# Giving ten semaphores of the two layers a starting count of one, with the waits on them moved up to match

A Trainium2 kernel in raw Bass, reviewed for correctness before it was run.

## The reference

~~~python
import numpy as np
import jax
import jax.numpy as jnp
def _softmax(x, axis=-1):
    return jax.nn.softmax(x, axis=axis)
def _gelu(x):
    return jax.nn.gelu(x, approximate=True)
def _silu(x):
    return jax.nn.silu(x)
def _sigmoid(x):
    return jax.nn.sigmoid(x)
def _layernorm(x, axis=-1, eps=1e-5):
    m = jnp.mean(x, axis=axis, keepdims=True)
    v = jnp.var(x, axis=axis, keepdims=True)
    return (x - m) / jnp.sqrt(v + eps)
def _scatter_add(tgt, idx, src, axis=0):
    return tgt.at[idx].add(src)
def _segment_sum(src, seg, n):
    return jax.ops.segment_sum(src, seg, n)
kernel_name = 'mk_conv_preact_d2_conv_nhwc192_93ac73'
def setup_inputs(seed: int = 0):
    np.random.seed(seed)
    _w = jnp.asarray
    def _rec_inputs():
        import jax
        import jax.numpy as jnp
        _gk = jax.random.key(seed)
        x = -0.000357 + 1 * jax.random.normal(jax.random.fold_in(_gk, 1), (32, 56, 56, 192), jnp.float32)
        return x
    x = _rec_inputs()
    def _L0_conv_setup():
        import jax, jax.numpy as jnp
        import numpy as np
        WIN = 7
        SHIFT = 3
        HEADS = 6
        def _rel_position_index():
            ch = np.arange(WIN)
            coords = np.stack(np.meshgrid(ch, ch, indexing='ij')).reshape(2, -1)
            rel = coords[:, :, None] - coords[:, None, :]
            rel = rel.transpose(1, 2, 0).copy()
            rel[:, :, 0] += WIN - 1
            rel[:, :, 1] += WIN - 1
            rel[:, :, 0] *= 2 * WIN - 1
            return rel.sum(-1).reshape(-1)
        def _shift_mask(pH, pW):
            m = np.zeros((pH, pW), dtype=np.float32)
            h_slices = ((0, pH - WIN), (pH - WIN, pH - SHIFT), (pH - SHIFT, pH))
            w_slices = ((0, pW - WIN), (pW - WIN, pW - SHIFT), (pW - SHIFT, pW))
            count = 0
            for h0, h1 in h_slices:
                for w0, w1 in w_slices:
                    m[h0:h1, w0:w1] = count
                    count += 1
            nWh, nWw = (pH // WIN, pW // WIN)
            m = m.reshape(nWh, WIN, nWw, WIN).transpose(0, 2, 1, 3).reshape(-1, WIN * WIN)
            diff = m[:, None, :] - m[:, :, None]
            return np.where(diff != 0, np.float32(-100.0), np.float32(0.0))
        REL_INDEX = _rel_position_index()
        key = jax.random.key(seed)
        ks = jax.random.split(key, 6)
        B, H, W, C = (32, 56, 56, 192)
        return {'x': jax.random.normal(ks[0], (B, H, W, C), dtype=jnp.float32), 'qkv_weight': jax.random.normal(ks[1], (3 * C, C), dtype=jnp.float32) * 0.02, 'qkv_bias': jax.random.normal(ks[2], (3 * C,), dtype=jnp.float32) * 0.02, 'proj_weight': jax.random.normal(ks[3], (C, C), dtype=jnp.float32) * 0.02, 'proj_bias': jax.random.normal(ks[4], (C,), dtype=jnp.float32) * 0.02, 'rel_bias_table': jax.random.normal(ks[5], ((2 * WIN - 1) ** 2, HEADS), dtype=jnp.float32) * 0.02}
    _L0_conv_all = _L0_conv_setup()
    _L0_conv_in = {k: v for k, v in _L0_conv_all.items() if k in ('qkv_weight', 'qkv_bias', 'proj_weight', 'proj_bias', 'rel_bias_table', )}
    del _L0_conv_all
    def _L1_conv_setup():
        import jax, jax.numpy as jnp
        import numpy as np
        DIM = 192
        HEADS = 6
        HEAD_DIM = DIM // HEADS
        K = 3
        PAD = 1
        STRIDE = 2
        SCALE = HEAD_DIM ** (-0.5)
        B, H, W = (16, 56, 56)
        key = jax.random.key(seed)
        ks = jax.random.split(key, 6)
        x = jax.random.normal(ks[0], (B, H, W, DIM), jnp.float32)
        Wv = jax.random.normal(ks[1], (DIM, DIM), jnp.float32) * 0.05
        Wa = jax.random.normal(ks[2], (DIM, K ** 4 * HEADS), jnp.float32) * 0.05
        ba = jax.random.normal(ks[3], (K ** 4 * HEADS,), jnp.float32) * 0.01
        Wp = jax.random.normal(ks[4], (DIM, DIM), jnp.float32) * 0.05
        bp = jax.random.normal(ks[5], (DIM,), jnp.float32) * 0.01
        return {'x': x, 'Wv': Wv, 'Wa': Wa, 'ba': ba, 'Wp': Wp, 'bp': bp}
    _L1_conv_all = _L1_conv_setup()
    _L1_conv_in = {k: v for k, v in _L1_conv_all.items() if k in ('Wv', 'Wa', 'ba', 'Wp', 'bp', )}
    del _L1_conv_all
    return {
        "x": x,
        "L0_conv_qkv_weight": _L0_conv_in["qkv_weight"],
        "L0_conv_qkv_bias": _L0_conv_in["qkv_bias"],
        "L0_conv_proj_weight": _L0_conv_in["proj_weight"],
        "L0_conv_proj_bias": _L0_conv_in["proj_bias"],
        "L0_conv_rel_bias_table": _L0_conv_in["rel_bias_table"],
        "L1_conv_Wv": _L1_conv_in["Wv"],
        "L1_conv_Wa": _L1_conv_in["Wa"],
        "L1_conv_ba": _L1_conv_in["ba"],
        "L1_conv_Wp": _L1_conv_in["Wp"],
        "L1_conv_bp": _L1_conv_in["bp"],
    }
def reference(x, L0_conv_qkv_weight, L0_conv_qkv_bias, L0_conv_proj_weight, L0_conv_proj_bias, L0_conv_rel_bias_table, L1_conv_Wv, L1_conv_Wa, L1_conv_ba, L1_conv_Wp, L1_conv_bp):
    import jax
    import jax.numpy as jnp
    def _L0_conv_ref(x, qkv_weight, qkv_bias, proj_weight, proj_bias, rel_bias_table):
        import jax, jax.numpy as jnp
        import numpy as np
        WIN = 7
        SHIFT = 3
        HEADS = 6
        def _rel_position_index():
            ch = np.arange(WIN)
            coords = np.stack(np.meshgrid(ch, ch, indexing='ij')).reshape(2, -1)
            rel = coords[:, :, None] - coords[:, None, :]
            rel = rel.transpose(1, 2, 0).copy()
            rel[:, :, 0] += WIN - 1
            rel[:, :, 1] += WIN - 1
            rel[:, :, 0] *= 2 * WIN - 1
            return rel.sum(-1).reshape(-1)
        def _shift_mask(pH, pW):
            m = np.zeros((pH, pW), dtype=np.float32)
            h_slices = ((0, pH - WIN), (pH - WIN, pH - SHIFT), (pH - SHIFT, pH))
            w_slices = ((0, pW - WIN), (pW - WIN, pW - SHIFT), (pW - SHIFT, pW))
            count = 0
            for h0, h1 in h_slices:
                for w0, w1 in w_slices:
                    m[h0:h1, w0:w1] = count
                    count += 1
            nWh, nWw = (pH // WIN, pW // WIN)
            m = m.reshape(nWh, WIN, nWw, WIN).transpose(0, 2, 1, 3).reshape(-1, WIN * WIN)
            diff = m[:, None, :] - m[:, :, None]
            return np.where(diff != 0, np.float32(-100.0), np.float32(0.0))
        REL_INDEX = _rel_position_index()
        B, H, W, C = x.shape
        head_dim = C // HEADS
        N = WIN * WIN
        pad_b = (WIN - H % WIN) % WIN
        pad_r = (WIN - W % WIN) % WIN
        x = jnp.pad(x, ((0, 0), (0, pad_b), (0, pad_r), (0, 0)))
        pH, pW = (H + pad_b, W + pad_r)
        sh = [SHIFT if WIN < pH else 0, SHIFT if WIN < pW else 0]
        shifted = sh[0] + sh[1] > 0
        if shifted:
            x = jnp.roll(x, (-sh[0], -sh[1]), axis=(1, 2))
        nWh, nWw = (pH // WIN, pW // WIN)
        nW = nWh * nWw
        xw = x.reshape(B, nWh, WIN, nWw, WIN, C).transpose(0, 1, 3, 2, 4, 5).reshape(B * nW, N, C)
        qkv = xw @ qkv_weight.T + qkv_bias
        qkv = qkv.reshape(B * nW, N, 3, HEADS, head_dim).transpose(2, 0, 3, 1, 4)
        q, k, v = (qkv[0], qkv[1], qkv[2])
        q = q * head_dim ** (-0.5)
        attn = jnp.einsum('whnd,whmd->whnm', q, k)
        rel_bias = rel_bias_table[REL_INDEX].reshape(N, N, HEADS).transpose(2, 0, 1)
        attn = attn + rel_bias[None]
        if shifted:
            mask = jnp.asarray(_shift_mask(pH, pW))
            attn = attn.reshape(B, nW, HEADS, N, N) + mask[None, :, None]
            attn = attn.reshape(B * nW, HEADS, N, N)
        attn = jax.nn.softmax(attn, axis=-1)
        out = jnp.einsum('whnm,whmd->whnd', attn, v)
        out = out.transpose(0, 2, 1, 3).reshape(B * nW, N, C)
        out = out @ proj_weight.T + proj_bias
        out = out.reshape(B, nWh, nWw, WIN, WIN, C).transpose(0, 1, 3, 2, 4, 5).reshape(B, pH, pW, C)
        if shifted:
            out = jnp.roll(out, (sh[0], sh[1]), axis=(1, 2))
        return out[:, :H, :W, :]
    def _L1_conv_ref(x, Wv, Wa, ba, Wp, bp):
        import jax, jax.numpy as jnp
        import numpy as np
        DIM = 192
        HEADS = 6
        HEAD_DIM = DIM // HEADS
        K = 3
        PAD = 1
        STRIDE = 2
        SCALE = HEAD_DIM ** (-0.5)
        B, H, W = (16, 56, 56)
        Bn, Hn, Wn, C = x.shape
        h = -(-Hn // STRIDE)
        w = -(-Wn // STRIDE)
        KK = K * K
        v = x @ Wv
        vp = jnp.pad(v, ((0, 0), (PAD, PAD), (PAD, PAD), (0, 0)))
        patches = jnp.stack([vp[:, i:i + STRIDE * h:STRIDE, j:j + STRIDE * w:STRIDE, :] for i in range(K) for j in range(K)], axis=3)
        patches = patches.reshape(Bn, h * w, KK, HEADS, HEAD_DIM)
        pooled = x.reshape(Bn, h, STRIDE, w, STRIDE, C).mean(axis=(2, 4))
        a = pooled.reshape(Bn, h * w, C) @ Wa + ba
        a = a.reshape(Bn, h * w, HEADS, KK, KK) * SCALE
        a = jax.nn.softmax(a, axis=-1)
        out = jnp.einsum('bnhpq,bnqhd->bnphd', a, patches)
        out = out.reshape(Bn, h, w, KK, C)
        acc = jnp.zeros((Bn, Hn + 2 * PAD, Wn + 2 * PAD, C), x.dtype)
        idx = 0
        for i in range(K):
            for j in range(K):
                acc = acc.at[:, i:i + STRIDE * h:STRIDE, j:j + STRIDE * w:STRIDE, :].add(out[:, :, :, idx, :])
                idx += 1
        y = acc[:, PAD:PAD + Hn, PAD:PAD + Wn, :]
        return y @ Wp + bp
    def _gn(v, G=32, eps=1e-5):
        B_, H_, W_, C_ = v.shape
        g = v.reshape(B_, H_, W_, G, C_ // G)
        m = jnp.mean(g, axis=(1, 2, 4), keepdims=True)
        s = jnp.var(g, axis=(1, 2, 4), keepdims=True)
        return ((g - m) / jnp.sqrt(s + eps)).reshape(v.shape)
    def _ln_c(v, eps=1e-6):
        m = jnp.mean(v, axis=-1, keepdims=True)
        s = jnp.var(v, axis=-1, keepdims=True)
        return (v - m) / jnp.sqrt(s + eps)
    def _ln_t(v, eps=1e-5):
        m = jnp.mean(v, axis=-1, keepdims=True)
        s = jnp.var(v, axis=-1, keepdims=True)
        return (v - m) / jnp.sqrt(s + eps)
    def _to_tokens(v):
        B_, H_, W_, C_ = v.shape
        return v.reshape(B_, H_ * W_, C_)
    def _from_tokens(t, like):
        return t.reshape(like.shape)
    x = x + _L0_conv_ref(_gn(x), L0_conv_qkv_weight, L0_conv_qkv_bias, L0_conv_proj_weight, L0_conv_proj_bias, L0_conv_rel_bias_table)
    x = x + _L1_conv_ref(_gn(x), L1_conv_Wv, L1_conv_Wa, L1_conv_ba, L1_conv_Wp, L1_conv_bp)
    return x
_drawn_inputs = setup_inputs
def setup_inputs(seed=0):
    import zlib
    import numpy as np
    out = dict(_drawn_inputs(seed))
    spreads = {}
    factors = {'L0_conv_qkv_weight': 3.592,
     'L0_conv_qkv_bias': 8.0,
     'L0_conv_proj_weight': 3.165,
     'L0_conv_rel_bias_table': 8.0,
     'L1_conv_Wa': 4.302,
     'L1_conv_ba': 64.0,
     'L1_conv_bp': 5.531}
    for name, (base, spread) in spreads.items():
        noise = np.random.default_rng([zlib.crc32(name.encode()), seed]).standard_normal(out[name].shape)
        drawn = base * np.exp(spread * noise) if base else spread * noise
        out[name] = jnp.asarray(drawn.astype(out[name].dtype))
    for name, factor in factors.items():
        out[name] = (out[name] * factor).astype(out[name].dtype)
    return out
~~~

## The kernel before

This version passed the check below.

Parts that the change does not touch are left out, as marked.

~~~python
from contextlib import ExitStack
import numpy as np
import concourse.bass as bass
from concourse import mybir
F32 = mybir.dt.float32
ALU = mybir.AluOpType
ACT = mybir.ActivationFunctionType
AX = mybir.AxisListType
B, H, W, C = 32, 56, 56, 192
HEADS, HD = 6, 32
WIN, SHIFT = 7, 3
NTOK = WIN * WIN
NWIN = H // WIN
ROW = NWIN * NTOK
CH = 96
NC = C // CH
HC = HEADS // NC
GROUPS = 32
GC = C // GROUPS
GN_EPS = 1e-5
PADW = 64
PAIRS = NWIN // 2
QSCALE = HD ** -0.5
LOGIT = HC * NTOK
K = 3
KK = K * K
HN = H // 2
HALF = HN // 2
SX = 32
IP = 32
RAS = 60
PJ = KK * HALF
AH = HC * KK * KK
BN = 6
STAT_STEPS = 16 + 2 + 4 + 3
def at(eng, sem, value):
    if isinstance(value, int) and value <= 0:
        return
    eng.wait_ge(sem, value)
class Stats:
    def __init__(self, sb, sem, tag, psum, gmat, x_row, passed):
        self.bn = sb("bn_" + tag, [CH, NC, NWIN, BN])
        self.mv = sb("mv_" + tag, [CH, NC, 2])
        self.dev = sb("dev_" + tag, [CH, NC])
        self.gmean = sb("gmean_" + tag, [CH, NC])
        self.norm = sb("norm_" + tag, [CH, 2, 2, NC])
        self.var = sb("var_" + tag, [CH, NC])
        self.std = sb("std_" + tag, [CH, NC])
        self.rooted = sem("rooted_" + tag)
        self.passed = passed
        self.step = sem("stat_step_" + tag)
# ... lines 52 to 57 left out
    def aggregate(self, dve, i):
        dve.wait_ge(self.step, i * STAT_STEPS + 16)
        dve.sem_inc(self.passed, 1)
        for c in range(NC):
            dve.bn_aggr(self.mv[:, c, :], self.bn[:, c, :, :].rearrange("p a b -> p (a b)")) \
# ... lines 63 to 98 left out
def window_layer(nc, x_in, x1, w_qkv, b_qk, b_v, w_proj, b_proj, rel, mask, gmat_d, kmask_d, ident_d):
    with ExitStack() as ctx:
        def sb(name, shape):
            return ctx.enter_context(nc.sbuf_tensor(name, shape, F32))
        def sem(name):
            return ctx.enter_context(nc.semaphore(name))
        bank = [ctx.enter_context(nc.psum_tensor(f"l0_bank{i}", [128, 512], F32)) for i in range(8)]
        QK, VB, PT, OB = bank[0:2], bank[2], bank[5:7], bank[7]
# ... lines 107 to 114 left out
        gmat = sb("gmat", [CH, CH])
        kmask = sb("kmask", [CH, HC])
        ident = sb("ident", [128, 128])
        rel_sb = sb("rel_sb", [128, HEADS, NTOK])
# ... lines 119 to 121 left out
        q = sb("q", [CH, 2, NC, NWIN, PADW])
        kbd = sb("kbd", [CH, 2, NC, HC, ROW])
        vbd = sb("vbd", [128, 2, NWIN, 3, 2 * HD])
        logit = sb("logit", [128, PAIRS, HEADS, NTOK])
# ... lines 126 to 139 left out
        v_raw, v_ready = sem("v_raw"), sem("v_ready")
        s_raw, s_biased = sem("s_raw"), sem("s_biased")
        top_ready, centred = sem("top_ready"), sem("centred")
        exp_ready, total_ready, rtotal_ready = sem("exp_ready"), sem("total_ready"), sem("rtotal_ready")
        prob_ready = sem("prob_ready")
        pt_raw, pt_ready = sem("pt_raw"), sem("pt_ready")
        pv_done = sem("pv_done")
        o_raw, o_ready = sem("o_raw"), sem("o_ready")
        proj_raw, res_done = sem("proj_raw"), sem("res_done")
        NCONST = 11
        stats = Stats(sb, sem, "l0", OB[0:CH, :], gmat,
# ... lines 151 to 154 left out
        def act_norm(act, r, i, s):
            at(act, stats.step, (i + 1) * STAT_STEPS)
            at(act, v_raw, 2 * (r - 1))
            for c in range(NC):
                scale, shift = stats.affine_of(i, c)
                act.activation(xn[:, s, c, :, 0:NTOK], x_row(r, c), ACT.Identity, bias=shift,
                               scale=scale).then_inc(xn_ready, 1)
        def pe_qk(pe, r, s, which):
            pe.wait_ge(xn_ready, 2 * (r + 1))
            for c in range(NC):
                if which == 0:
                    at(pe, res_done, 2 * (r - 1))
                else:
                    pe.wait_ge(q_ready, 2 * r + c + 1)
                for kc in range(NC):
                    mm = pe.matmul(QK[c][0:CH, 0:ROW], wqkv[:, kc, which * C + c * CH:which * C + (c + 1) * CH],
                                   xn[:, s, kc, :, 0:NTOK], start=(kc == 0), stop=(kc == NC - 1))
                mm.then_inc(k_raw if which else q_raw, 1)
        def act_q(act, r, s):
            at(act, s_raw, 2 * (r - 1))
            for c in range(NC):
                act.wait_ge(q_raw, 2 * r + c + 1)
                act.activation(q[:, s, c, :, 0:NTOK],
                               QK[c][0:CH, 0:ROW].rearrange("p (w n) -> p w n", n=NTOK), ACT.Identity,
                               bias=bqs[:, c:c + 1], scale=QSCALE).then_inc(q_ready, 1)
        def dve_k(dve, r, s):
            at(dve, s_raw, 2 * (r - 1))
            for c in range(NC):
                dve.wait_ge(k_raw, 2 * r + c + 1)
                dve.scalar_tensor_tensor(
                    out=kbd[:, s, c, :, :],
                    in0=QK[c][0:CH, 0:ROW].unsqueeze(1).broadcast_to([CH, HC, ROW]),
                    scalar=bqk[:, 2 + c:3 + c],
                    in1=kmask[:, :].unsqueeze(2).broadcast_to([CH, HC, ROW]),
                    op0=ALU.add, op1=ALU.mult).then_inc(k_ready, 1)
        def pe_v(pe, r, s):
            for half in range(2):
                at(pe, v_ready, 2 * r + half)
                for p in range(2):
                    for kc in range(NC):
                        mm = pe.matmul(VB[:, p * C:(p + 1) * C],
                                       xn[:, s, kc, 4 * half + 2 * p:4 * half + 2 * p + 2, :]
                                       .rearrange("p w n -> p (w n)"),
                                       wqkv[:, kc, 2 * C:3 * C], start=(kc == 0), stop=(kc == NC - 1))
                mm.then_inc(v_raw, 1)
        def dve_v(dve, r, s):
            at(dve, pv_done, 4 * (r - 1))
            for half in range(2):
                dve.wait_ge(v_raw, 2 * r + half + 1)
                for w in range(2):
                    for odd in range(2):
                        src = VB[64 * w:64 * w + 64, 0:2 * C].rearrange(
                            "p (a h o d) -> p a h o d", a=2, h=3, o=2)[:, :, :, odd, :]
                        dst = vbd[64 * odd:64 * odd + 64, s, 4 * half + w:4 * half + w + 3:2, :,
                                  odd * HD:(odd + 1) * HD]
                        cp = dve.tensor_copy(dst, src)
                cp.then_inc(v_ready, 1)
        def pe_logits(pe, r, s):
            pe.wait_ge(k_ready, 2 * (r + 1))
            for half in range(2):
                at(pe, s_biased, 2 * r + half)
                for p in range(2):
                    for w in range(2):
                        win = 4 * half + 2 * p + w
                        for c in range(NC):
                            mm = pe.matmul(s_ctx[p][64 * w:64 * w + 64, c * LOGIT:(c + 1) * LOGIT],
                                           q[:, s, c, win, :],
                                           kbd[:, s, c, :, win * NTOK:(win + 1) * NTOK],
                                           start=True, stop=True)
                mm.then_inc(s_raw, 1)
        def dve_softmax_top(dve, r, last_row):
            for half in range(2):
                dve.wait_ge(s_raw, 2 * r + half + 1)
                at(dve, exp_ready, r)
                for p in range(2):
                    add = dve.tensor_tensor(
                        logit[:, 2 * half + p, :, :].rearrange("p h m -> p (h m)"),
                        s_ctx[p][:, 0:2 * LOGIT],
                        bias[:, last_row, 2 * half + p, :, :].rearrange("p h m -> p (h m)"), ALU.add)
                add.then_inc(s_biased, 1)
            dve.wait_ge(s_biased, 2 * (r + 1))
            dve.tensor_reduce(top[:, :], logit[:, :, :, :].rearrange("p a h m -> p (a h) m"),
                              AX.X, ALU.max).then_inc(top_ready, 1)
        def pool_centre(pool, r):
            pool.wait_ge(top_ready, r + 1)
            lg = logit[:, :, :, :].rearrange("p a h m -> p (a h) m")
            pool.tensor_tensor(lg, lg, top[:, :].unsqueeze(2).broadcast_to([128, PAIRS * HEADS, NTOK]),
                               ALU.subtract).then_inc(centred, 1)
        def act_exp(act, r, s):
            act.wait_ge(centred, r + 1)
            at(act, pt_raw, 4 * (r - 1))
            act.activation(prob[:, s, :, :, 0:NTOK].rearrange("p a h m -> p (a h) m"),
                           logit[:, :, :, :].rearrange("p a h m -> p (a h) m"), ACT.Exp) \
                .then_inc(exp_ready, 1)
        def dve_total(dve, r, s):
            dve.wait_ge(exp_ready, r + 1)
            at(dve, prob_ready, r)
            dve.tensor_reduce(total[:, :], prob[:, s, :, :, 0:NTOK].rearrange("p a h m -> p (a h) m"),
                              AX.X, ALU.add).then_inc(total_ready, 1)
            dve.wait_ge(total_ready, r + 1)
            dve.reciprocal(rtotal[:, :], total[:, :]).then_inc(rtotal_ready, 1)
        def pool_scale(pool, r, s):
            pool.wait_ge(rtotal_ready, r + 1)
            pr = prob[:, s, :, :, 0:NTOK].rearrange("p a h m -> p (a h) m")
            pool.tensor_tensor(pr, pr, rtotal[:, :].unsqueeze(2).broadcast_to([128, PAIRS * HEADS, NTOK]),
                               ALU.mult).then_inc(prob_ready, 1)
        def pe_attend(pe, r, s):
            pe.wait_ge(prob_ready, r + 1)
            def turn(p):
                at(pe, pt_ready, 4 * r + max(p - 1, 0))
                for hp in range(3):
                    mm = pe.transpose(PT[p % 2][:, hp * 128:(hp + 1) * 128],
                                      prob[:, s, p, 2 * hp:2 * hp + 2, :].rearrange("p h m -> p (h m)"),
                                      ident[:, :])
                mm.then_inc(pt_raw, 1)
            def attend(p):
                pe.wait_ge(pt_ready, 4 * r + p + 1)
                if p % 2 == 0:
                    at(pe, o_ready, 2 * r + p // 2)
                    if p == 0:
                        pe.wait_ge(v_ready, 2 * (r + 1))
                for w in range(2):
                    col = (2 * (p % 2) + w) * NTOK
                    for hp in range(3):
                        rows = 64 * (hp % 2)
                        cols = col + (hp // 2) * (ROW // 2)
                        mm = pe.matmul(OB[rows:rows + 64, cols:cols + NTOK], vbd[:, s, 2 * p + w, hp, :],
                                       pt[:, p % 2, hp, 64 * w:64 * w + NTOK], start=True, stop=True)
                mm.then_inc(pv_done, 1)
            turn(0)
            for p in range(PAIRS):
                if p + 1 < PAIRS:
                    turn(p + 1)
                attend(p)
        def act_attend(act, r, s):
            for p in range(PAIRS):
                act.wait_ge(pt_raw, 4 * r + p + 1)
                at(act, pv_done, 4 * r + max(p - 1, 0))
                act.activation(pt[:, p % 2, :, :].rearrange("p h n -> p (h n)"), PT[p % 2][:, 0:384],
                               ACT.Copy).then_inc(pt_ready, 1)
                if p % 2 == 1:
                    half = p // 2
                    act.wait_ge(pv_done, 4 * r + p + 1)
                    lo, hi = half * (ROW // 2), (half + 1) * (ROW // 2)
                    act.activation(o[:, s, 0, lo:hi], OB[:, 0:ROW // 2], ACT.Identity, bias=bv[:, 0:1])
                    act.activation(o[0:64, s, 1, lo:hi], OB[0:64, ROW // 2:ROW], ACT.Identity,
                                   bias=bv[0:64, 1:2]).then_inc(o_ready, 1)
        def pe_proj(pe, r, s, k_after):
            pe.wait_ge(o_ready, 2 * (r + 1))
            for c in range(NC):
                if k_after:
                    pe.wait_ge(k_ready, 2 * (r + 1) + c + 1)
                else:
                    pe.wait_ge(res_done, 2 * r)
                pe.matmul(QK[c][0:CH, 0:ROW], wp_sb[:, 0, c * CH:(c + 1) * CH], o[:, s, 0, :],
                          start=True, stop=False)
                pe.matmul(QK[c][0:CH, 0:ROW], wp_sb[0:64, 1, c * CH:(c + 1) * CH], o[0:64, s, 1, :],
                          start=False, stop=True).then_inc(proj_raw, 1)
        def dve_residual(dve, r):
            for c in range(NC):
                dve.wait_ge(proj_raw, 2 * r + c + 1)
                row = x[:, bass.ds(r % (2 * NWIN), 1), c, :].rearrange("p a n -> p (a n)")
                dve.scalar_tensor_tensor(out=row, in0=QK[c][0:CH, 0:ROW], scalar=bp[:, c:c + 1], in1=row,
                                         op0=ALU.add, op1=ALU.add).then_inc(res_done, 1)
        def pe_front(pe, r, s):
            pe_qk(pe, r, s, 0)
# ... lines 321 to 329 left out
        @block.sync
        def _(sp):
            for src, dst in ((w_qkv, wqkv[:, :, :]), (w_proj[0:128, :], wp_sb[:, 0, :]),
                             (w_proj[128:192, :], wp_sb[0:64, 1, :]), (b_qk, bqk[:, :]), (b_v, bv[:, :]),
                             (b_proj, bp[:, :]), (gmat_d, gmat[:, :]), (kmask_d, kmask[:, :]),
                             (ident_d, ident[:, :]), (rel, rel_sb[:, :, :]), (mask, mask_sb[:, :, :, :])):
                sp.dma_start(dst, src).then_inc(consts, 16)
            def load(i, slot):
                sp.dma_start(x[:, slot * NWIN:(slot + 1) * NWIN, :, :].rearrange("p a c n -> p (a c n)"),
                             x_in[bass.ds(i, 1), :, :].rearrange("a p n -> (a p) n")).then_inc(x_loaded, 16)
            def store(i, slot):
                sp.wait_ge(res_done, 2 * NWIN * (i + 1))
                sp.dma_start(x1[bass.ds(i, 1), :, :].rearrange("a p n -> (a p) n"),
                             x[:, slot * NWIN:(slot + 1) * NWIN, :, :].rearrange("p a c n -> p (a c n)")) \
                    .then_inc(x_stored, 16)
                sp.wait_ge(x_stored, 16 * (i + 1))
            load(0, 0)
            sp.wait_ge(x_loaded, 16)
            load(1, 1)
            with sp.Fori(0, B // 2 - 1) as pair:
                for slot in range(2):
                    store(2 * pair + slot, slot)
                    sp.wait_ge(x_loaded, 16 * (2 * pair + slot + 2))
                    load(2 * pair + slot + 2, slot)
            for slot in range(2):
                store(B - 2 + slot, slot)
        @block.gpsimd
        def _(pool):
            for t in (xn[:, :, :, :, NTOK:PADW], q[:, :, :, :, NTOK:PADW], prob[:, :, :, :, NTOK:PADW],
                      vbd[:, :, :, :, :]):
                pool.memset(t, 0.0).then_inc(zeroed, 1)
            def row(r, s):
                pool_centre(pool, r)
                pool_scale(pool, r, s)
            row(0, 0)
            def image(i, last):
                with pool.Fori(0, 3) as p:
                    row(i * NWIN + 2 * p + 1, 1)
                    row(i * NWIN + 2 * p + 2, 0)
                row(i * NWIN + 7, 1)
# ... lines 370 to 474 left out
def outlook_layer(nc, x1, out, w_v, w_a, b_a, w_proj, b_proj, gmat_d):
    with ExitStack() as ctx:
        def sb(name, shape):
            return ctx.enter_context(nc.sbuf_tensor(name, shape, F32))
        def sem(name):
            return ctx.enter_context(nc.semaphore(name))
        bank = [ctx.enter_context(nc.psum_tensor(f"l1_bank{i}", [128, 512], F32)) for i in range(8)]
        VB = bank[7]
        IB = 4
        NB = HN // IB
        NG = NC * 2
        NH = NG * HC
# ... lines 487 to 498 left out
        a = sb("a", [128, HALF, AH])
        top = sb("top1", [128, HC, HALF * KK])
        rtotal = sb("rtotal1", [128, HC, HALF * KK])
        z = sb("z", [CH, PJ * SX])
        t = sb("t", [CH, 2, PJ * IP])
# ... lines 504 to 513 left out
        v_raw, v_ready = sem("v1_raw"), sem("v1_ready")
        o_raw, o_ready = sem("o1_raw"), sem("o1_ready")
        folded, y_ready = sem("folded"), sem("y_ready")
        proj_raw, res_done = sem("proj1_raw"), sem("res1_done")
        FOLDS = KK
        stats = Stats(sb, sem, "l1", VB[0:CH, :], gmat, lambda i, row, c: x[:, row, c, :], passed)
        def act_norm(act, i):
            act.wait_ge(stats.step, (i + 1) * STAT_STEPS)
            at(act, v_raw, NG * NB * i)
            for row in range(NWIN):
                for c in range(NC):
# ... lines 525 to 532 left out
        def pool_wrap_xn(pool, i):
            pool.wait_ge(xn_raw, 32 * (i + 1))
            pool.sem_inc(passed, 1)
            for c in range(NC):
                pool.tensor_copy(xn[:, c, 0, SHIFT + 1:RAS, 1:SHIFT + 1],
# ... lines 538 to 540 left out
            pool.wait_ge(xn_ready, 6 * i + 4)
            pool.sem_inc(passed, 1)
            for c in range(NC):
                pool.tensor_copy(xn[:, c, :, 1:SHIFT + 1, :], xn[:, c, :, H + 1:RAS, :]).then_inc(xn_ready, 1)
        def dve_pool(dve, i):
            dve.wait_ge(xn_ready, 6 * (i + 1))
            for c in range(NC):
                at(dve, pooled_ready, 2 * i + c)
                dve.tensor_tensor(rowsum[:, :, :, :], xn[:, c, :, 1:H + 1:2, 1:2 * HALF + 1],
                                  xn[:, c, :, 2:H + 2:2, 1:2 * HALF + 1], ALU.add).then_inc(rowsum_ready, 1)
# ... lines 551 to 554 left out
        def pe_logits(pe, i):
            pe.wait_ge(pooled_ready, 2 * (i + 1))
            for jp in range(HALF // 2):
                lb = bank[4 + jp % 2]
                if jp < 2:
                    at(pe, o_ready, NG * NB * i)
                else:
                    pe.wait_ge(a_biased, (HALF // 2) * i + jp - 1)
# ... lines 563 to 571 left out
        def dve_logits(dve, i):
            at(dve, z_ready, NH * i)
            for jp in range(HALF // 2):
                dve.wait_ge(a_raw, (HALF // 2) * i + jp + 1)
# ... lines 576 to 581 left out
        def dve_centre(dve, i, h):
            if h == 0:
                dve.wait_ge(a_biased, (HALF // 2) * (i + 1))
            dve.tensor_reduce(top[:, h, :].rearrange("P (j p) -> P j p", p=KK), part(h), AX.X, ALU.max) \
                .then_inc(top_ready, 1)
            dve.wait_ge(top_ready, HC * i + h + 1)
            dve.tensor_tensor(part(h), part(h), wide(top, h), ALU.subtract).then_inc(a_centred, 1)
        def act_exp(act, i, h):
            act.wait_ge(a_centred, HC * i + h + 1)
            act.activation(part(h), part(h), ACT.Exp, scale=QSCALE).then_inc(a_exp, 1)
        def dve_total(dve, i, h):
            dve.wait_ge(a_exp, HC * i + h + 1)
            at(dve, a_ready, HC * i)
            dve.tensor_reduce(top[:, h, :].rearrange("P (j p) -> P j p", p=KK), part(h), AX.X, ALU.add) \
                .then_inc(total_ready, 1)
            dve.wait_ge(total_ready, HC * i + h + 1)
            dve.reciprocal(rtotal[:, h, :], top[:, h, :]).then_inc(rtotal_ready, 1)
        def dve_softmax(dve, i):
# ... lines 600 to 606 left out
        def pool_scale(pool, i, h):
            pool.wait_ge(rtotal_ready, HC * i + h + 1)
            pool.tensor_tensor(part(h), part(h), wide(rtotal, h), ALU.mult).then_inc(a_ready, 1)
        def act_spread(act, i, hs):
            g, h = hs // HC, hs % HC
            act.wait_ge(a_ready, HC * i + h + 1)
            at(act, t_ready, NH * i + hs)
            for qy in range(K):
                first = z[32 * qy:32 * qy + 32, 0:1]
                diagonal = bass.AP(first.tensor, first.offset,
                                   [[first.ap[0][0], 32], [HALF * SX, KK], [SX + 2, HALF], [1, K]])
                src = a[32 * g:32 * g + 32, :, h * KK * KK:(h + 1) * KK * KK].rearrange(
                    "P j (p u v) -> P u p j v", u=K, v=K)[:, qy, :, :, :]
                cp = act.activation(diagonal, src, ACT.Copy)
            cp.then_inc(z_ready, 1)
        def dve_turn(dve, i, hs):
            dve.wait_ge(z_ready, NH * i + hs + 1)
            at(dve, o_raw, NB * NH * i + NB * max(hs - 1, 0))
            dve.transpose(t[:, hs % 2, :], z[:, :]).then_inc(t_ready, 1)
        def pe_values(pe, i, g, kb):
            c, f = g // 2, g % 2
            at(pe, v_ready, NB * (NG * i + g) + kb)
            for k in range(IB):
                row = 2 * (IB * kb + k)
                for kc in range(NC):
                    mm = pe.matmul(VB[0:CH, k * CH:(k + 1) * CH],
                                   xn[:, kc, f, row:row + K, :].rearrange("p r x -> p (r x)"),
                                   wv[:, kc, c * CH:(c + 1) * CH], start=(kc == 0), stop=(kc == NC - 1))
            mm.then_inc(v_raw, 1)
        def act_values(act, i, g, kb):
            act.wait_ge(v_raw, NB * (NG * i + g) + kb + 1)
            act.activation(v[:, IB * kb:IB * (kb + 1), :].rearrange("p i d -> p (i d)"),
                           VB[0:CH, 0:IB * CH], ACT.Copy).then_inc(v_ready, 1)
        def pe_head(pe, i, hs, last):
            g, h = hs // HC, hs % HC
            pe.wait_ge(t_ready, NH * i + hs + 1)
            for kb in range(NB):
                if h == 0:
                    pe.wait_ge(v_ready, NB * (NG * i + g) + kb + 1)
                    if g > 0:
                        pe.wait_ge(o_ready, NB * (NG * i + g - 1) + kb + 1)
                for k in range(IB):
                    row = IB * kb + k
                    mm = pe.matmul(bank[kb][32 * h:32 * h + 32, k * PJ:(k + 1) * PJ],
                                   v[:, row, HD * h:HD * (h + 1)],
                                   t[:, hs % 2, :].rearrange("p (n i) -> p n i", i=IP)[:, :, row],
                                   start=True, stop=True)
                mm.then_inc(o_raw, 1)
                if h == HC - 1 and g < NG - 1:
                    pe_values(pe, i, g + 1, kb)
        def act_outputs(act, i, g):
            for kb in range(NB):
                act.wait_ge(o_raw, NB * (NH * i + g * HC + HC - 1) + kb + 1)
                at(act, folded, FOLDS * (NG * i + g))
                act.activation(o[:, IB * kb:IB * (kb + 1), :].rearrange("p i n -> p (i n)"),
                               bank[kb][0:CH, 0:IB * PJ], ACT.Copy).then_inc(o_ready, 1)
                if g < NG - 1:
                    act_values(act, i, g + 1, kb)
        def pool_fold(pool, i, g):
            c, f = g // 2, g % 2
            pool.wait_ge(o_ready, NB * (NG * i + g + 1))
            if g == 0:
                at(pool, proj_raw, 2 * NWIN * i)
            pool.sem_inc(passed, 1)
            order = [(1, 1), (1, 2), (2, 1), (2, 2), (0, 1), (0, 2), (1, 0), (2, 0), (0, 0)]
            for n, (py, px) in enumerate(order):
                i0 = 1 if py == 0 else 0
                j0 = 1 if px == 0 and f == 0 else 0
                r0, c0 = 2 * i0 + py, 2 * HALF * f + 2 * j0 + px
                dst = y[:, c, r0:r0 + 2 * (HN - i0) - 1:2, c0:c0 + 2 * (HALF - j0) - 1:2]
                src = o[:, i0:HN, (K * py + px) * HALF + j0:(K * py + px + 1) * HALF]
                if n < 4:
                    pool.tensor_copy(dst, src).then_inc(folded, 1)
                else:
                    pool.wait_ge(folded, FOLDS * (NG * i + g) + n)
                    pool.tensor_tensor(dst, dst, src, ALU.add).then_inc(folded, 1)
        def pool_wrap_y(pool, i):
            pool.wait_ge(folded, FOLDS * NG * (i + 1))
            pool.sem_inc(passed, 1)
            for c in range(NC):
                pool.tensor_copy(y[:, c, 1:H + 1, W + 1:RAS], y[:, c, 1:H + 1, 1:SHIFT + 1]).then_inc(y_ready, 1)
            pool.wait_ge(y_ready, 4 * i + 2)
            pool.sem_inc(passed, 1)
            for c in range(NC):
                pool.tensor_copy(y[:, c, H + 1:RAS, 1:RAS], y[:, c, 1:SHIFT + 1, 1:RAS]).then_inc(y_ready, 1)
        def pe_proj(pe, i):
            pe.wait_ge(y_ready, 4 * (i + 1))
            for row in range(NWIN):
                n = NWIN * i + row
                if row >= 2:
                    pe.wait_ge(res_done, 2 * (n - 1))
                first = WIN * row + SHIFT + 1
                for c in range(NC):
                    for kc in range(NC):
                        mm = pe.matmul(bank[2 * (row % 2) + c][0:CH, 0:ROW], wp_sb[:, kc, c * CH:(c + 1) * CH],
                                       y[:, kc, first:first + WIN, SHIFT + 1:RAS]
                                       .rearrange("p r (w n) -> p w r n", n=WIN),
                                       start=(kc == 0), stop=(kc == NC - 1))
                    mm.then_inc(proj_raw, 1)
        def dve_residual(dve, i):
            for row in range(NWIN):
                n = NWIN * i + row
                dve.wait_ge(res_loaded, 16 * (n + 1))
                for c in range(NC):
                    dve.wait_ge(proj_raw, 2 * n + c + 1)
                    r = res[:, row % 2, c, :]
                    dve.scalar_tensor_tensor(out=r, in0=bank[2 * (row % 2) + c][0:CH, 0:ROW],
                                             scalar=bp[:, c:c + 1], in1=r, op0=ALU.add, op1=ALU.add) \
                        .then_inc(res_done, 1)
        block = ctx.enter_context(nc.Block())
        @block.sync
        def _(sp):
            for src, dst in ((w_v, wv[:, :, :]), (w_a, wa[:, :, :]), (w_proj, wp_sb[:, :, :]),
                             (b_proj, bp[:, :]), (gmat_d, gmat[:, :]),
                             (b_a[0:1, :].broadcast_to([64, AH]), ba[0:64, :]),
                             (b_a[1:2, :].broadcast_to([64, AH]), ba[64:128, :])):
                sp.dma_start(dst, src).then_inc(consts, 16)
            def load_image(i):
                sp.dma_start(x[:, :, :, :].rearrange("p a c n -> p (a c n)"),
                             x1[bass.ds(i, 1), :, :].rearrange("a p n -> (a p) n")).then_inc(x_loaded, 16)
            def load_row(n, i, row):
                sp.dma_start(res[:, row % 2, :, :].rearrange("p c n -> p (c n)"),
                             x1[bass.ds(i, 1), :, NC * ROW * row:NC * ROW * (row + 1)]
                             .rearrange("a p n -> (a p) n")).then_inc(res_loaded, 16)
            def rows(i, last):
                for row in range(NWIN):
                    n = NWIN * i + row
                    sp.wait_ge(res_done, 2 * (n + 1))
                    sp.dma_start(out[bass.ds(i, 1), :, NC * ROW * row:NC * ROW * (row + 1)]
                                 .rearrange("a p n -> (a p) n"),
                                 res[:, row % 2, :, :].rearrange("p c n -> p (c n)")).then_inc(out_stored, 16)
                    sp.wait_ge(out_stored, 16 * (n + 1))
                    if not (last and row >= NWIN - 2):
                        sp.wait_ge(res_loaded, 16 * (n + 2))
                        nxt = row + 2
                        load_row(n + 2, i + nxt // NWIN, nxt % NWIN)
            load_image(0)
            load_row(0, 0, 0)
            sp.wait_ge(res_loaded, 16)
            load_row(1, 0, 1)
            with sp.Fori(0, B - 1) as i:
                sp.wait_ge(xn_raw, 32 * (i + 1))
                load_image(i + 1)
                rows(i, False)
            rows(B - 1, True)
        @block.gpsimd
        def _(pool):
            for t0 in (xn[:, :, :, :, :], pooled[:, :, :, :, :], z[:, :], y[:, :, :, :]):
                pool.memset(t0, 0.0).then_inc(zeroed, 1)
            pool_wrap_xn(pool, 0)
            for h in range(HC):
                pool_scale(pool, 0, h)
            def image(i, last):
                for g in range(NG - 1):
                    pool_fold(pool, i, g)
                if not last:
                    pool_wrap_xn(pool, i + 1)
                pool_fold(pool, i, NG - 1)
                pool_wrap_y(pool, i)
                if not last:
                    for h in range(HC):
                        pool_scale(pool, i + 1, h)
            with pool.Fori(0, B - 1) as i:
# ... lines 770 to 772 left out
        def _(dve):
# ... lines 774 to 783 left out
            def image(i, last):
                for hs in range(NH):
                    dve_turn(dve, i, hs)
                    if last:
# ... lines 788 to 808 left out
        def _(act):
            act.wait_ge(zeroed, 4)
            act.wait_ge(x_loaded, 16)
            def begin(i):
                for h in range(HC):
                    act_exp(act, i, h)
                act_spread(act, i, 0)
                for kb in range(NB):
                    act_values(act, i, 0, kb)
            stats.root(act, 0)
            act_norm(act, 0)
            begin(0)
            def image(i, last):
                for hs in range(NH):
                    if hs + 1 < NH:
                        act_spread(act, i, hs + 1)
                    if hs == 7 and not last:
                        stats.root(act, i + 1)
                    if hs == NH - HC and not last:
                        act.wait_ge(x_loaded, 16 * (i + 2))
                        act_norm(act, i + 1)
                    if hs % HC == HC - 1:
                        act_outputs(act, i, hs // HC)
                if not last:
                    begin(i + 1)
# ... lines 834 to 837 left out
        def _(pe):
            pe.wait_ge(consts, 16 * 7)
            pe.wait_ge(zeroed, 4)
            stats.mean_mm(pe, 0)
            stats.var_mm(pe, 0)
            pe_logits(pe, 0)
            pe.wait_ge(stats.step, STAT_STEPS)
            for kb in range(NB):
                pe_values(pe, 0, 0, kb)
            def image(i, last):
                pe.wait_ge(a_biased, (HALF // 2) * (i + 1))
                at(pe, res_done, 2 * NWIN * i)
                for hs in range(NH):
                    if hs in (5, 8) and not last:
                        pe.wait_ge(stats.step, (i + 1) * STAT_STEPS + (20 if hs == 5 else 23))
                    pe_head(pe, i, hs, last)
                    if hs == 4 and not last:
                        pe.wait_ge(v_ready, NB * (NG * i + 2))
                        stats.mean_mm(pe, i + 1)
                    if hs == 6 and not last:
                        pe.wait_ge(v_ready, NB * (NG * i + 3))
                        stats.var_mm(pe, i + 1)
                if not last:
                    pe_logits(pe, i + 1)
                pe_proj(pe, i)
                if not last:
                    for kb in range(NB):
                        pe_values(pe, i + 1, 0, kb)
            with pe.Fori(0, B - 1) as i:
                image(i, False)
            image(B - 1, True)
def preact_block(nc, x, w_qkv, b_qk, b_v, w_proj, b_proj, rel, mask, gmat, kmask, ident, w_v, w_a, b_a,
                 w_proj1, b_proj1, out):
    x1 = nc.dram_tensor("x1_scratch", [B, CH, NWIN * NC * ROW], F32, kind="Internal").ap()
# ... lines 872 to 897 left out
def kernel(**inputs):
# ... lines 899 to 909 left out
    arrays = {
# ... lines 911 to 918 left out
        "gmat": np.kron(np.eye(CH // GC), np.full((GC, GC), 1.0 / GC)).astype(np.float32),
        "kmask": np.kron(np.eye(HC), np.ones((HD, 1))).astype(np.float32),
        "ident": np.eye(128, dtype=np.float32),
        "w_v": chunked(a["L1_conv_Wv"]),
# ... lines 923 to 928 left out
    aps = [nc.dram_tensor("in_" + name, v.shape, F32, kind="ExternalInput").ap() for name, v in arrays.items()]
    out = nc.dram_tensor("out", [B, CH, NWIN * NC * ROW], F32, kind="ExternalOutput").ap()
# ... lines 931 to 934 left out
~~~

## The change

Several waits compute their target from a loop register, and on the first trip that target is zero. The change gives each semaphore concerned one extra count at the head of its block, from the GpSimd stream through `start_at_one`. Every wait on those semaphores is raised by one through `past`. Each wait then has a positive target and is still met by the same producer instruction as before.

~~~diff
--- before.py
+++ after.py
@@ -36,8 +36,13 @@
 def at(eng, sem, value):
     if isinstance(value, int) and value <= 0:
         return
     eng.wait_ge(sem, value)
+def past(eng, sem, value):
+    at(eng, sem, value + 1)
+def start_at_one(eng, *sems):
+    for s in sems:
+        eng.sem_inc(s, 1)
 class Stats:
     def __init__(self, sb, sem, tag, psum, gmat, x_row, passed):
         self.bn = sb("bn_" + tag, [CH, NC, NWIN, BN])
         self.mv = sb("mv_" + tag, [CH, NC, 2])
@@ -162,24 +167,24 @@
         def pe_qk(pe, r, s, which):
             pe.wait_ge(xn_ready, 2 * (r + 1))
             for c in range(NC):
                 if which == 0:
-                    at(pe, res_done, 2 * (r - 1))
+                    past(pe, res_done, 2 * (r - 1))
                 else:
                     pe.wait_ge(q_ready, 2 * r + c + 1)
                 for kc in range(NC):
                     mm = pe.matmul(QK[c][0:CH, 0:ROW], wqkv[:, kc, which * C + c * CH:which * C + (c + 1) * CH],
                                    xn[:, s, kc, :, 0:NTOK], start=(kc == 0), stop=(kc == NC - 1))
                 mm.then_inc(k_raw if which else q_raw, 1)
         def act_q(act, r, s):
-            at(act, s_raw, 2 * (r - 1))
+            past(act, s_raw, 2 * (r - 1))
             for c in range(NC):
                 act.wait_ge(q_raw, 2 * r + c + 1)
                 act.activation(q[:, s, c, :, 0:NTOK],
                                QK[c][0:CH, 0:ROW].rearrange("p (w n) -> p w n", n=NTOK), ACT.Identity,
                                bias=bqs[:, c:c + 1], scale=QSCALE).then_inc(q_ready, 1)
         def dve_k(dve, r, s):
-            at(dve, s_raw, 2 * (r - 1))
+            past(dve, s_raw, 2 * (r - 1))
             for c in range(NC):
                 dve.wait_ge(k_raw, 2 * r + c + 1)
                 dve.scalar_tensor_tensor(
                     out=kbd[:, s, c, :, :],
@@ -197,9 +202,9 @@
                                        .rearrange("p w n -> p (w n)"),
                                        wqkv[:, kc, 2 * C:3 * C], start=(kc == 0), stop=(kc == NC - 1))
                 mm.then_inc(v_raw, 1)
         def dve_v(dve, r, s):
-            at(dve, pv_done, 4 * (r - 1))
+            past(dve, pv_done, 4 * (r - 1))
             for half in range(2):
                 dve.wait_ge(v_raw, 2 * r + half + 1)
                 for w in range(2):
                     for odd in range(2):
@@ -223,9 +228,9 @@
                                            start=True, stop=True)
                 mm.then_inc(s_raw, 1)
         def dve_softmax_top(dve, r, last_row):
             for half in range(2):
-                dve.wait_ge(s_raw, 2 * r + half + 1)
+                past(dve, s_raw, 2 * r + half + 1)
                 at(dve, exp_ready, r)
                 for p in range(2):
                     add = dve.tensor_tensor(
                         logit[:, 2 * half + p, :, :].rearrange("p h m -> p (h m)"),
@@ -241,9 +246,9 @@
             pool.tensor_tensor(lg, lg, top[:, :].unsqueeze(2).broadcast_to([128, PAIRS * HEADS, NTOK]),
                                ALU.subtract).then_inc(centred, 1)
         def act_exp(act, r, s):
             act.wait_ge(centred, r + 1)
-            at(act, pt_raw, 4 * (r - 1))
+            past(act, pt_raw, 4 * (r - 1))
             act.activation(prob[:, s, :, :, 0:NTOK].rearrange("p a h m -> p (a h) m"),
                            logit[:, :, :, :].rearrange("p a h m -> p (a h) m"), ACT.Exp) \
                 .then_inc(exp_ready, 1)
         def dve_total(dve, r, s):
@@ -260,18 +265,18 @@
                                ALU.mult).then_inc(prob_ready, 1)
         def pe_attend(pe, r, s):
             pe.wait_ge(prob_ready, r + 1)
             def turn(p):
-                at(pe, pt_ready, 4 * r + max(p - 1, 0))
+                past(pe, pt_ready, 4 * r + max(p - 1, 0))
                 for hp in range(3):
                     mm = pe.transpose(PT[p % 2][:, hp * 128:(hp + 1) * 128],
                                       prob[:, s, p, 2 * hp:2 * hp + 2, :].rearrange("p h m -> p (h m)"),
                                       ident[:, :])
                 mm.then_inc(pt_raw, 1)
             def attend(p):
-                pe.wait_ge(pt_ready, 4 * r + p + 1)
+                past(pe, pt_ready, 4 * r + p + 1)
                 if p % 2 == 0:
-                    at(pe, o_ready, 2 * r + p // 2)
+                    past(pe, o_ready, 2 * r + p // 2)
                     if p == 0:
                         pe.wait_ge(v_ready, 2 * (r + 1))
                 for w in range(2):
                     col = (2 * (p % 2) + w) * NTOK
@@ -287,26 +292,26 @@
                     turn(p + 1)
                 attend(p)
         def act_attend(act, r, s):
             for p in range(PAIRS):
-                act.wait_ge(pt_raw, 4 * r + p + 1)
-                at(act, pv_done, 4 * r + max(p - 1, 0))
+                past(act, pt_raw, 4 * r + p + 1)
+                past(act, pv_done, 4 * r + max(p - 1, 0))
                 act.activation(pt[:, p % 2, :, :].rearrange("p h n -> p (h n)"), PT[p % 2][:, 0:384],
                                ACT.Copy).then_inc(pt_ready, 1)
                 if p % 2 == 1:
                     half = p // 2
-                    act.wait_ge(pv_done, 4 * r + p + 1)
+                    past(act, pv_done, 4 * r + p + 1)
                     lo, hi = half * (ROW // 2), (half + 1) * (ROW // 2)
                     act.activation(o[:, s, 0, lo:hi], OB[:, 0:ROW // 2], ACT.Identity, bias=bv[:, 0:1])
                     act.activation(o[0:64, s, 1, lo:hi], OB[0:64, ROW // 2:ROW], ACT.Identity,
                                    bias=bv[0:64, 1:2]).then_inc(o_ready, 1)
         def pe_proj(pe, r, s, k_after):
-            pe.wait_ge(o_ready, 2 * (r + 1))
+            past(pe, o_ready, 2 * (r + 1))
             for c in range(NC):
                 if k_after:
                     pe.wait_ge(k_ready, 2 * (r + 1) + c + 1)
                 else:
-                    pe.wait_ge(res_done, 2 * r)
+                    past(pe, res_done, 2 * r)
                 pe.matmul(QK[c][0:CH, 0:ROW], wp_sb[:, 0, c * CH:(c + 1) * CH], o[:, s, 0, :],
                           start=True, stop=False)
                 pe.matmul(QK[c][0:CH, 0:ROW], wp_sb[0:64, 1, c * CH:(c + 1) * CH], o[0:64, s, 1, :],
                           start=False, stop=True).then_inc(proj_raw, 1)
@@ -337,9 +342,9 @@
             def load(i, slot):
                 sp.dma_start(x[:, slot * NWIN:(slot + 1) * NWIN, :, :].rearrange("p a c n -> p (a c n)"),
                              x_in[bass.ds(i, 1), :, :].rearrange("a p n -> (a p) n")).then_inc(x_loaded, 16)
             def store(i, slot):
-                sp.wait_ge(res_done, 2 * NWIN * (i + 1))
+                past(sp, res_done, 2 * NWIN * (i + 1))
                 sp.dma_start(x1[bass.ds(i, 1), :, :].rearrange("a p n -> (a p) n"),
                              x[:, slot * NWIN:(slot + 1) * NWIN, :, :].rearrange("p a c n -> p (a c n)")) \
                     .then_inc(x_stored, 16)
                 sp.wait_ge(x_stored, 16 * (i + 1))
@@ -354,8 +359,9 @@
             for slot in range(2):
                 store(B - 2 + slot, slot)
         @block.gpsimd
         def _(pool):
+            start_at_one(pool, res_done, s_raw, pv_done, pt_raw, pt_ready, o_ready)
             for t in (xn[:, :, :, :, NTOK:PADW], q[:, :, :, :, NTOK:PADW], prob[:, :, :, :, NTOK:PADW],
                       vbd[:, :, :, :, :]):
                 pool.memset(t, 0.0).then_inc(zeroed, 1)
             def row(r, s):
@@ -620,9 +626,9 @@
                 cp = act.activation(diagonal, src, ACT.Copy)
             cp.then_inc(z_ready, 1)
         def dve_turn(dve, i, hs):
             dve.wait_ge(z_ready, NH * i + hs + 1)
-            at(dve, o_raw, NB * NH * i + NB * max(hs - 1, 0))
+            past(dve, o_raw, NB * NH * i + NB * max(hs - 1, 0))
             dve.transpose(t[:, hs % 2, :], z[:, :]).then_inc(t_ready, 1)
         def pe_values(pe, i, g, kb):
             c, f = g // 2, g % 2
             at(pe, v_ready, NB * (NG * i + g) + kb)
@@ -655,19 +661,19 @@
                 if h == HC - 1 and g < NG - 1:
                     pe_values(pe, i, g + 1, kb)
         def act_outputs(act, i, g):
             for kb in range(NB):
-                act.wait_ge(o_raw, NB * (NH * i + g * HC + HC - 1) + kb + 1)
-                at(act, folded, FOLDS * (NG * i + g))
+                past(act, o_raw, NB * (NH * i + g * HC + HC - 1) + kb + 1)
+                past(act, folded, FOLDS * (NG * i + g))
                 act.activation(o[:, IB * kb:IB * (kb + 1), :].rearrange("p i n -> p (i n)"),
                                bank[kb][0:CH, 0:IB * PJ], ACT.Copy).then_inc(o_ready, 1)
                 if g < NG - 1:
                     act_values(act, i, g + 1, kb)
         def pool_fold(pool, i, g):
             c, f = g // 2, g % 2
             pool.wait_ge(o_ready, NB * (NG * i + g + 1))
             if g == 0:
-                at(pool, proj_raw, 2 * NWIN * i)
+                past(pool, proj_raw, 2 * NWIN * i)
             pool.sem_inc(passed, 1)
             order = [(1, 1), (1, 2), (2, 1), (2, 2), (0, 1), (0, 2), (1, 0), (2, 0), (0, 0)]
             for n, (py, px) in enumerate(order):
                 i0 = 1 if py == 0 else 0
@@ -677,12 +683,12 @@
                 src = o[:, i0:HN, (K * py + px) * HALF + j0:(K * py + px + 1) * HALF]
                 if n < 4:
                     pool.tensor_copy(dst, src).then_inc(folded, 1)
                 else:
-                    pool.wait_ge(folded, FOLDS * (NG * i + g) + n)
+                    past(pool, folded, FOLDS * (NG * i + g) + n)
                     pool.tensor_tensor(dst, dst, src, ALU.add).then_inc(folded, 1)
         def pool_wrap_y(pool, i):
-            pool.wait_ge(folded, FOLDS * NG * (i + 1))
+            past(pool, folded, FOLDS * NG * (i + 1))
             pool.sem_inc(passed, 1)
             for c in range(NC):
                 pool.tensor_copy(y[:, c, 1:H + 1, W + 1:RAS], y[:, c, 1:H + 1, 1:SHIFT + 1]).then_inc(y_ready, 1)
             pool.wait_ge(y_ready, 4 * i + 2)
@@ -693,9 +699,9 @@
             pe.wait_ge(y_ready, 4 * (i + 1))
             for row in range(NWIN):
                 n = NWIN * i + row
                 if row >= 2:
-                    pe.wait_ge(res_done, 2 * (n - 1))
+                    past(pe, res_done, 2 * (n - 1))
                 first = WIN * row + SHIFT + 1
                 for c in range(NC):
                     for kc in range(NC):
                         mm = pe.matmul(bank[2 * (row % 2) + c][0:CH, 0:ROW], wp_sb[:, kc, c * CH:(c + 1) * CH],
@@ -707,9 +713,9 @@
             for row in range(NWIN):
                 n = NWIN * i + row
                 dve.wait_ge(res_loaded, 16 * (n + 1))
                 for c in range(NC):
-                    dve.wait_ge(proj_raw, 2 * n + c + 1)
+                    past(dve, proj_raw, 2 * n + c + 1)
                     r = res[:, row % 2, c, :]
                     dve.scalar_tensor_tensor(out=r, in0=bank[2 * (row % 2) + c][0:CH, 0:ROW],
                                              scalar=bp[:, c:c + 1], in1=r, op0=ALU.add, op1=ALU.add) \
                         .then_inc(res_done, 1)
@@ -730,9 +736,9 @@
                              .rearrange("a p n -> (a p) n")).then_inc(res_loaded, 16)
             def rows(i, last):
                 for row in range(NWIN):
                     n = NWIN * i + row
-                    sp.wait_ge(res_done, 2 * (n + 1))
+                    past(sp, res_done, 2 * (n + 1))
                     sp.dma_start(out[bass.ds(i, 1), :, NC * ROW * row:NC * ROW * (row + 1)]
                                  .rearrange("a p n -> (a p) n"),
                                  res[:, row % 2, :, :].rearrange("p c n -> p (c n)")).then_inc(out_stored, 16)
                     sp.wait_ge(out_stored, 16 * (n + 1))
@@ -750,8 +756,9 @@
                 rows(i, False)
             rows(B - 1, True)
         @block.gpsimd
         def _(pool):
+            start_at_one(pool, o_raw, folded, proj_raw, res_done)
             for t0 in (xn[:, :, :, :, :], pooled[:, :, :, :, :], z[:, :], y[:, :, :, :]):
                 pool.memset(t0, 0.0).then_inc(zeroed, 1)
             pool_wrap_xn(pool, 0)
             for h in range(HC):
@@ -845,9 +852,9 @@
             for kb in range(NB):
                 pe_values(pe, 0, 0, kb)
             def image(i, last):
                 pe.wait_ge(a_biased, (HALF // 2) * (i + 1))
-                at(pe, res_done, 2 * NWIN * i)
+                past(pe, res_done, 2 * NWIN * i)
                 for hs in range(NH):
                     if hs in (5, 8) and not last:
                         pe.wait_ge(stats.step, (i + 1) * STAT_STEPS + (20 if hs == 5 else 23))
                     pe_head(pe, i, hs, last)
~~~

## The check

The check is the build for the chip, then a run in the instruction-level simulator with its race detector on. The run must end, and the outputs must be finite and agree with the reference within bounds. The ways it can end:

A. it passes
B. a data race: two accesses to the same memory (SBUF, PSUM or DRAM) that nothing orders, a PSUM bank conflict among them
C. a semaphore race: a wait that different increments can meet, or an increment or clear that is not ordered with a wait and can change what the wait sees
D. deadlock or hang: instructions wait on each other for ever, whether the build finds the cycle, the simulator stops, or the run times out
E. NaN or inf turns up in an output or on the way
F. wrong values: finite, but they differ from the reference by more than the check allows
G. a read of memory that was never written or still holds another tile's data, or an access out of bounds
H. the build refuses the kernel: no space, an operand or instruction that the hardware rules do not allow, or a check of the builder such as low-precision accumulation
I. the chip stops the program with an error

## The review, before the run

Data flow, tiles, shapes and arithmetic are unchanged. The risk lies in three things: semaphores biased without all their waits raised, waits raised on unbiased semaphores, and the extra count racing with the real ones.

**Window layer, bias list against waits.** The list is `res_done, s_raw, pv_done, pt_raw, pt_ready, o_ready`.
- `res_done`: `pe_qk`, the `else` branch of `pe_proj`, and `store` all use `past`.
- `s_raw`: `act_q`, `dve_k` and `dve_softmax_top` are raised.
- `pv_done`: `dve_v` and both waits in `act_attend` are raised.
- `pt_raw`: `act_exp` and `act_attend` are raised.
- `pt_ready`: `turn` and `attend` are raised.
- `o_ready`: `attend` and `pe_proj` are raised.
- `v_raw`, `v_ready`, `proj_raw`, `k_ready` and `exp_ready` are neither biased nor raised here.

**Outlook layer.** The list is `o_raw, folded, proj_raw, res_done`.
- `o_raw`: `dve_turn` and `act_outputs` are raised.
- `folded`: `act_outputs`, `pool_fold` and `pool_wrap_y` are raised.
- `proj_raw`: `pool_fold` and `dve_residual` are raised.
- `res_done`: `pe_proj`, `rows` and PE's `image` are raised.
- `o_ready` is unbiased in this layer, and its waits in `pe_head`, `pool_fold` and `pe_logits` stay plain. The shared names `res_done`, `proj_raw` and `o_ready` are separate objects per function, so the differing treatment is consistent.

**Totals.**
- Window `res_done` ends at 1 + 2·8·32 = 513, and `store(31)` waits for 512 + 1.
- `folded` ends at 1 + 9·4·32 = 1153, and the last `pool_wrap_y` waits for 1153.
- `o_raw` ends at 1 + 7·12·32 = 2689. The last `act_outputs` waits for 7·(12·31 + 11) + 6 + 1 + 1 = 2689.

No wait asks for more than arrives.

**First trips.** With integer r = 0, `past(…, 2 * (r - 1))` calls `at` with -1 and returns. A value of 0 becomes a real wait for 1, as in `turn(0)` and in `act_attend` at p = 0 and 1. The GpSimd stream supplies that count before its first memset and waits for nothing first, so no cycle forms.

**Can the extra count race with the real ones?** It must come before every other increment of the same semaphore, or a wait for 1 could be met by the wrong one. `start_at_one` precedes the memsets that raise `zeroed` in the same stream.
- In the outlook layer, PE and ACT both begin with `wait_ge(zeroed, 4)`. PE's `o_raw` and `proj_raw` counts therefore follow the bias.
- DVE's `res_done` there follows `proj_raw`. `folded` is raised only by GpSimd itself.
- In the window layer the PE prologue is not shown. PE reads the zeroed padding of `q` before its first `s_raw`, and that of `prob` before its first `pt_raw`. The earlier version passed the race check, so those reads are ordered after memsets.
- `pv_done` follows in PE order. ACT's `pt_ready` and `o_ready` follow `pt_raw` and `pv_done`, and DVE's `res_done` follows PE's projection.

All increments of each semaphore are thus in one order. The v-th real count is still the one that meets the wait, now numbered v + 1, so each wait orders what it ordered before.

**PSUM banks.** `QK`, `PT` and `OB`, and the outlook banks 0–7, keep the same fences because each shifted wait has the same producer. The statistics still share `OB` and `VB`, under unchanged code.

**Layer boundary.** The earlier version already raised `zeroed` and `consts` at the very start of the second block. The new `sem_inc` calls have the same exposure to whatever resets the semaphores.

**Build.** `sem_inc` on GpSimd is already used with `passed`. Adding 1 to a register expression is no new form, since `2 * r + half + 1` was already used.

**Least trust.** The unshown window-layer engine bodies deserve the least trust. A plain wait on a biased semaphore left there, for instance `o_ready` before the statistics write `OB`, would be one count short and give a PSUM race. The shown functions carry every expected consumer, and nothing suggests another.

Chances: A 89%, B 4%, C 4%, D 1%, E 0.3%, F 0.7%, G 0.3%, H 0.5%, I 0.2%.

Forecast: A.

## The result

The version passed the check.

## Which parts matter

Each of these was run through the same check:

- the change without its part at lines 271 to 303 (from `pe.wait_ge(pt_ready, 4 * r + p + 1)`) of the kernel before: read memory that it had not written, or went out of bounds ("RuntimeError: Attempt to read data for psum tensor l0_bank5 (id: 6) accessed memory that's uninitialized")
- the change without its part at lines 659 to 697 (from `act.wait_ge(o_raw, NB * (NH * i + g * HC + HC - 1) + kb + 1)`) of the kernel before: failed with a data race ("PsumBankConflict: PSUM bank conflict (core 0): Activation READ(l1_bank0) and the earlier PE WRITE(l1_bank0) both use PSUM bank 0, partitions 64-95, and nothing orders them: the earlier instruction is PE instruction #18670 and engine Activation is only synchronized with PE instructions through #18666. Two engines may not access one 2048-byte PSUM bank within the same 32-partition quadrant at the same time, reads included and whether or not their bytes overlap (here partitions 64-95 on PE and 0-95 on Activation): the bank is one single-ported RAM per parti")

## Why

The change keeps one identity: on every biased semaphore each printed wait asks for exactly one more than before. The producer that met target v before now meets v + 1. `past` adds the one on the wait side and `start_at_one` adds it on the count side. The two runs with a part left out show failures when the count side moves and some of the waits do not.

**Window layer, the hand-over of `PT`.** PE writes `PT` in `turn` and raises `pt_raw`. ACT reads it after `past(act, pt_raw, 4 * r + p + 1)`. At r = 0, p = 0 the raised target is 2: the bias plus the first real count.

The part at lines 271 to 303 covers six waits: two in `attend`, three in `act_attend`, and the `o_ready` wait of `pe_proj`. Without it the bias stayed, and ACT's plain wait for `pt_raw` at 1 was met by the bias alone. `PT` is `bank[5:7]`, so ACT's first read is of bank 5, which no transpose had written yet. The tool names l0_bank5 as uninitialised. The other five plain waits would also be one count short. The run stopped at its first failure, so it does not show what each would have done alone.

**Outlook layer, the banks read by `act_outputs`.** With HC = 3 and NB = 7, ACT must wait until the third head of group g has filled bank kb. The unbiased target for kb = 0 is 7·(12i + 3g + 2) + 1. Left unraised, with one bias count present, it is met after 7·(12i + 3g + 2) real counts. That is the last block of head h = 1, before head h = 2 has written bank 0.

The second run shows this. PE was writing partitions 64-95, which is `32 * h` for h = 2. ACT was synchronised only through #18666 while the write was #18670. The gap of four fits the IB = 4 matmuls of one kb block. That part also left out the raised waits on `folded`, `proj_raw` and `res_done` (in `pe_proj`), whose separate effects the run does not show.

**The first trip.** `past(pe, res_done, 2 * NWIN * i)` at i = 0 waits for 1. DVE raises `res_done` only after PE's later `pe_proj`, so this wait needs the bias. Without the second `start_at_one` PE would stand there for ever by the code (not run). GpSimd issues the bias ahead of its memsets and waits for nothing before it in that block, so no cycle forms.

**The bias against the first real counts.** If a real count could land before the bias, a wait could be met by either. In the outlook layer PE waits with `pe.wait_ge(zeroed, 4)` before any `o_raw` or `proj_raw`. DVE's `res_done` follows `proj_raw`, and GpSimd alone raises `folded`. In the window layer PE's first `s_raw` and `pt_raw` follow reads of padding that GpSimd zeroes. The remaining biased semaphores follow from those. The full version passed with the race detector on, which agrees. A version with the bias moved behind the memsets was not run.

**Same name, different object.** `o_ready` is biased in the window layer and not in the outlook layer, and the waits match in each. Listing it in the second `start_at_one` would leave the plain waits in `pool_fold` and `pe_head` one count early (not run). Raising a wait on an unbiased semaphore would ask for one count too many. Where the wait already asked for the total, as `folded` would at 1153 against 1152 counts without its bias, it could then never be met (not run).

**What is not settled.** The version before the change passed too, so the check did not need the change, and no printed run shows a wait with target zero failing. The other raised waits were not reverted one by one.

## On a chip

The extra counts rely on the GpSimd sequencer executing `sem_inc` before it dispatches the memsets that follow in its stream; this rests on the code's order, and no run on a chip is shown. The Trainium skill's "PSUM — Partial Sum Buffer" says the chip does not arbitrate two engines on one bank and quadrant but reports an error while data may be wrong, so a wait one count short would matter there too.

## The review in hindsight

The forecast was right. The step that decided it was the audit of each biased semaphore against every wait on it, layer by layer, together with "The shared names `res_done`, `proj_raw` and `o_ready` are separate objects per function". Both reduced runs failed at places this audit covers.

The totals for `folded` and `o_raw`, 1153 and 2689, are correct and rule out a last wait on those two semaphores that asks for too much.

One point can be widened, the kind of failure. The review says that a plain wait on a biased semaphore left in the unshown window-layer engine bodies "would be one count short and give a PSUM race". Its example was `o_ready`, and no run tests it. For `pt_raw`, in a printed function, the run showed another kind: on the first row the bias alone meets the wait, and the first symptom is a read of unwritten PSUM. The target of 1 in `4 * r + p + 1` at r = 0, p = 0 shows this before any run.

## What to carry to other kernels

When a semaphore gets a starting count, list every wait on that object and check that each is raised by the same amount, with one list per scope where names repeat. A wait left plain is met one count too early: in the runs here that gave a read of unwritten PSUM at the first trip in one place and a PSUM bank conflict in another. Check also that the starting count is ordered before the first real increment, and that no wait on the last trip asks for more than the start plus all increments.
